# A change to a kernel

A Trainium2 kernel in Tile. Each change is traced through the code before it is run; then its result is given, and at the end why.

## The inputs

From the reference program:

~~~python
kernel_name = 'mk_conv_preact_d2_conv_nhwc192_2ff76a'
~~~

The reference program's inputs, by name, type and shape:

~~~text
x: float32 [4, 64, 64, 192]
L0_conv_in_proj_weight: float32 [768, 192]
L0_conv_out_proj_weight: float32 [192, 384]
L0_conv_x_proj_weight: float32 [4, 44, 384]
L0_conv_dt_projs_weight: float32 [4, 384, 12]
L0_conv_dt_projs_bias: float32 [4, 384]
L0_conv_A_logs: float32 [1536, 16]
L0_conv_Ds: float32 [1536]
L0_conv_out_norm_weight: float32 [384]
L0_conv_out_norm_bias: float32 [384]
L1_conv_W_in: float32 [192, 768]
L1_conv_conv_w: float32 [384, 1, 3, 3]
L1_conv_conv_b: float32 [384]
L1_conv_W_x: float32 [384, 44]
L1_conv_W_dt: float32 [12, 384]
L1_conv_b_dt: float32 [384]
L1_conv_A_log: float32 [384, 16]
L1_conv_D_param: float32 [384]
L1_conv_W_out: float32 [384, 192]
L1_conv_gamma: float32 [384]
L1_conv_beta: float32 [384]
~~~

## The kernel

This version passes the check below. Parts that the changes do not touch are left out, as marked.

~~~python
import math
from contextlib import ExitStack
import numpy as np
import concourse.bass as bass
import concourse.tile as tile
from concourse import mybir
from concourse._compat import with_exitstack
F32 = mybir.dt.float32
AF = mybir.ActivationFunctionType
ALU = mybir.AluOpType
NB, HW, CH = 4, 64, 192
L = HW * HW
DI, NS, DR, KD = 384, 16, 12, 4
ND = DI // 128
CB, NC2 = 96, 2
LC = 512
NCH = L // LC
NG = 2
NXD = DR + 2 * NS
NX = 64
NJ = LC // 128
SEG = 128
# ... lines 23 to 30 left out
class Layer:
    def __init__(self, tc, ctx, consts, second, w, scratch, alive=None):
# ... lines 33 to 35 left out
        self.ident, self.group, self.onesm, self.one = consts
        self.xg_dram, self.bc_pool = scratch
        self.n_xp = 1 if second else KD
        wp = ctx.enter_context(tc.tile_pool(name=f"w{second:d}", bufs=1))
# ... lines 40 to 43 left out
        self.w_xp = load("w_xp", [128, ND, self.n_xp, NXD])
        self.w_dt = load("w_dt", [DR, self.n_xp, DI])
        self.b_dt = load("b_dt", [128, self.n_xp, ND])
        self.gamma = load("gamma", [128, ND])
        self.beta = load("beta", [128, ND])
# ... lines 49 to 55 left out
        self.dsum = wp.tile([128, ND], F32, name=f"dsum_{second:d}")
# ... lines 57 to 64 left out
        self.ln_eps = wp.tile([128, 1], F32, name=f"ln_eps_{second:d}")
# ... lines 66 to 70 left out
    def run(self, src, dst):
        tc = self.tc
        with tc.tile_pool(name="u", bufs=1) as pu:
            self.u = pu.tile([128, ND, L], F32, name="u")
            self.project(src)
            with tc.tile_pool(name="y", bufs=1) as py:
                self.y = py.tile([128, ND, L], F32, name="y")
                self.scans()
                self.finish(src, dst)
# ... lines 80 to 91 left out
                xl = pl.tile([128, LC // 128, CH], F32, name="xl")
                nc.sync.dma_start(xl, src[t * LC : (t + 1) * LC, :].rearrange("(j p) c -> p j c", p=128))
                for i in range(NC2):
                    tp = pt.tile([CB, LC], F32, name="tp")
# ... lines 96 to 99 left out
            mv = ps.tile([CB, NC2, 2], F32, name="mv")
# ... lines 101 to 111 left out
            rs = ps.tile([CB, NC2], F32, name="rs")
# ... lines 113 to 119 left out
            def in_proj(e, t):
                pp = pm.tile([128, LC], F32, name="pp")
                for i in range(NC2):
                    nc.tensor.matmul(
                        pp,
                        w_in[:, i, e * 128 : (e + 1) * 128],
                        xT[:, i, t * LC : (t + 1) * LC],
                        start=(i == 0),
                        stop=(i == NC2 - 1),
                    )
                return pp
# ... lines 131 to 145 left out
                        cp = pm.tile([128, LC], F32, name="pp")
# ... lines 147 to 161 left out
                zg = pl.tile([128, ND, LC], F32, name="zg", bufs=2)
# ... lines 163 to 165 left out
    def scans(self):
        nc, tc, second = self.tc.nc, self.tc, self.second
        with ExitStack() as ctx:
# ... lines 169 to 193 left out
                xp = ps_x.tile([NXD, LC], F32, name="xp")
# ... lines 195 to 200 left out
                rows = self.bc_pool.tile([2 * NS, LC], F32, name="rows")
# ... lines 202 to 247 left out
            ready = prepare(*items[0])
            carry = {}
            for at, (k, c, first) in enumerate(items):
                ws = 0 if second else k
                dt, dtu, cum, rows = ready
                yp = [ps_y.tile([128, LC], F32, name="yp") for _ in range(ND)]
                for g in range(NS // NG):
# ... lines 255 to 266 left out
                    if second:
                        for i in range(NG):
                            n = g * NG + i
                            for d in range(ND):
                                nc.scalar.activation(
# ... lines 272 to 274 left out
                                    bias=self.ln_q,
                                    scale=self.A[:, ws, d, n : n + 1],
# ... lines 277 to 304 left out
                    if g == 1 and at + 1 < len(items):
                        ready = prepare(*items[at + 1])
                for d in range(ND):
                    to = view(self.y[:, d, :], k, c)
                    if k == 0 and not short:
                        nc.vector.scalar_tensor_tensor(
                            to, view(self.u[:, d, :], k, c), self.dsum[:, d : d + 1], fold(yp[d]), ALU.mult, ALU.add
                        )
                    else:
                        nc.vector.tensor_add(to, to, fold(yp[d]))
    def finish(self, src, dst):
        nc, tc = self.tc.nc, self.tc
        with ExitStack() as ctx:
            pool = lambda name, bufs, **k: ctx.enter_context(tc.tile_pool(name=name, bufs=bufs, **k))
            pl, pw = pool("fl", 2), pool("fw", 2)
            pm = pool("fm", 4, space=bass.MemoryType.PSUM)
            po = pool("fo", 4, space=bass.MemoryType.PSUM)
            nj = LC // 128
            w_out = ctx.enter_context(tc.tile_pool(name="fc", bufs=1)).tile([128, ND, CH], F32, name="w_out")
            nc.sync.dma_start(w_out, self.w["w_out"])
            for t in range(NCH):
                pos = lambda a: a[t * LC : (t + 1) * LC, :].rearrange("(j p) c -> p j c", p=128)
                zg = pl.tile([128, ND, LC], F32, name="zg")
                nc.sync.dma_start(zg, self.xg_dram[t])
                xl = pl.tile([128, nj, CH], F32, name="xl")
                nc.sync.dma_start(xl, pos(src))
                yt = self.y[:, :, t * LC : (t + 1) * LC]
                mean = pm.tile([128, LC], F32, name="mean", tag="m")
                for d in range(ND):
                    nc.tensor.matmul(mean, self.onesm, yt[:, d, :], start=(d == 0), stop=(d == ND - 1))
                dif = pw.tile([128, ND, LC], F32, name="dif")
                nc.vector.tensor_sub(dif, yt, bc(mean, 1, ND))
                sq = pw.tile([128, ND, LC], F32, name="sq")
                nc.scalar.activation(sq, dif, AF.Square)
                var = pm.tile([128, LC], F32, name="var", tag="m")
                for d in range(ND):
                    nc.tensor.matmul(var, self.onesm, sq[:, d, :], start=(d == 0), stop=(d == ND - 1))
                rs = pw.tile([128, LC], F32, name="rs")
                nc.scalar.activation(rs, var, AF.Sqrt, bias=self.ln_eps)
                nc.vector.reciprocal(rs, rs)
                nc.vector.tensor_mul(dif, dif, bc(rs, 1, ND))
                for d in range(ND):
                    nc.vector.tensor_scalar(
                        dif[:, d, :], dif[:, d, :], self.gamma[:, d : d + 1], self.beta[:, d : d + 1], ALU.mult, ALU.add
                    )
                nc.vector.tensor_mul(dif, dif, zg)
                ot = pw.tile([128, nj, CH], F32, name="ot")
                for j in range(nj):
                    op = po.tile([128, CH], F32, name="op")
                    for d in range(ND):
                        nc.tensor.matmul(
                            op,
                            dif[:, d, j * 128 : (j + 1) * 128],
                            w_out[:, d, :],
                            start=(d == 0),
                            stop=(d == ND - 1),
                        )
                    nc.vector.tensor_add(ot[:, j, :], op, xl[:, j, :])
                nc.sync.dma_start(pos(dst), ot)
class FirstLayer:
    def __init__(self, tc, ctx, consts, w, gate, dram):
        nc = tc.nc
# ... lines 367 to 373 stand in the diff
            nc.sync.dma_start(t, w[name])
            return t
        self.w_xp = load("w_xq2", [128, ND, 2, 2 * NX])
        self.w_dt = load("w_dtb", [DR + 1, KD, DI])
        self.gamma = load("gamma", [128, ND])
        self.beta = load("beta", [128, ND])
        self.A = load("A_log", [128, KD, ND, NS])
        nc.scalar.activation(self.A, self.A, AF.Exp)
        nc.vector.tensor_scalar_mul(self.A, self.A, -1.0)
        self.xbias = load("x_bias2", [2 * NX, 1])
        self.ln_eps = wp.tile([128, 1], F32, name="ln_eps_f")
# ... lines 385 to 398 stand in the diff
        stats = ps.tile([CB, NC2, NCH, nc.vector.BN_STATS_DIM], F32, name="stats")
        for t in range(NCH):
            xl = pl.tile([128, LC // 128, CH], F32, name="xl")
            nc.sync.dma_start(xl, src[t * LC : (t + 1) * LC, :].rearrange("(j p) c -> p j c", p=128))
            for i in range(NC2):
                tp = pt.tile([CB, LC], F32, name="tp")
                for j in range(LC // 128):
                    nc.tensor.transpose(tp[:, j * 128 : (j + 1) * 128], xl[:, j, i * CB : (i + 1) * CB], self.ident)
                nc.scalar.copy(xT[:, i, t * LC : (t + 1) * LC], tp)
                nc.vector.bn_stats(stats[:, i, t, :], tp)
        mv = ps.tile([CB, NC2, 2], F32, name="mv")
        for i in range(NC2):
            nc.vector.bn_aggr(mv[:, i, :], stats[:, i].rearrange("p t s -> p (t s)"))
        g1 = pt.tile([CB, 2 * NC2], F32, name="g1", tag="tp")
        nc.tensor.matmul(g1, self.group, mv.rearrange("p i s -> p (i s)"), start=True, stop=True)
        gs = ps.tile([CB, NC2, 2], F32, name="gs")
        nc.vector.tensor_copy(gs.rearrange("p i s -> p (i s)"), g1)
        dm = ps.tile([CB, NC2], F32, name="dm")
        nc.vector.tensor_sub(dm, mv[:, :, 0], gs[:, :, 0])
        nc.vector.tensor_mul(dm, dm, dm)
        g2 = pt.tile([CB, NC2], F32, name="g2", tag="tp")
        nc.tensor.matmul(g2, self.group, dm, start=True, stop=True)
        rs = ps.tile([CB, NC2], F32, name="rs")
        nc.vector.tensor_add(rs, gs[:, :, 1], g2)
        nc.scalar.activation(rs, rs, AF.Sqrt, bias=self.gn_eps[:CB])
        nc.vector.reciprocal(rs, rs)
        for i in range(NC2):
            nc.vector.tensor_scalar_mul(w_in[:, i, :], w_in[:, i, :], rs[:, i : i + 1])
        bp = pt.tile([128, 2 * ND], F32, name="bp", tag="tp")
        for e in range(2 * ND):
            for i in range(NC2):
                nc.tensor.matmul(
                    bp[:, e : e + 1],
                    w_in[:, i, e * 128 : (e + 1) * 128],
                    gs[:, i, 0:1],
                    start=(i == 0),
                    stop=(i == NC2 - 1),
                )
        nc.vector.tensor_scalar_mul(self.bias, bp, -1.0)
    def in_proj(self, pp, e, t):
        for i in range(NC2):
            self.tc.nc.tensor.matmul(
                pp,
                self.w_in[:, i, e * 128 : (e + 1) * 128],
                self.xT[:, i, t * LC : (t + 1) * LC],
                start=(i == 0),
# ... lines 445 to 501 stand in the diff
            pool = lambda name, bufs, **k: ctx.enter_context(tc.tile_pool(name=name, bufs=bufs, **k))
            p1, p2, p3, p7 = pool("b1", 1), pool("b2", 2), pool("b3", 3), pool("b7", 7)
            pk = pool("ca", 2)
            ps_y = pool("psy", 1, space=bass.MemoryType.PSUM)
            ps_x = pool("psx", 3, space=bass.MemoryType.PSUM)
            ps_m = pool("psm", 2, space=bass.MemoryType.PSUM)
            ident = self.ident
            n8 = LC // HW
            def along(ap, k):
                return ap if k < 2 else ap[:, ::-1]
            def last(ap, k):
                return ap[..., LC - 1 : LC] if k < 2 else ap[..., 0:1]
            def rows(tile_, dram, k, c):
                if k % 2 == 0:
                    return [(tile_, dram[c * LC : (c + 1) * LC, :].rearrange("(j p) e -> p j e", p=128))]
                v = dram.rearrange("(h w) e -> w h e", w=HW)[c * n8 : (c + 1) * n8]
                v = v.rearrange("(j s) h e -> s h j e", s=2)
                return [(tile_[s * HW : (s + 1) * HW], v[s]) for s in range(2)]
            def load(name, dram, k, c):
                t = p1.tile([128, NJ, DI], F32, name=name)
                for to, of in rows(t, dram, k, c):
                    nc.sync.dma_start(to, of)
                return t
            class Item:
                def __init__(self, k, c):
                    self.k, self.c = k, c
                    self.yold = None
                    r0 = k // 2 * NX
                    self.rows = xp_dram[k % 2][r0 : r0 + NX, c * LC : (c + 1) * LC]
                    self.dp = [None] * ND
                    self.first = c == (0 if k < 2 else NCH - 1)
                def load_rows(self):
                    self.xd = p2.tile([NX, LC], F32, name="xd")
                    nc.sync.dma_start(self.xd, self.rows)
                def turn_b(self):
                    self.bp = ps_m.tile([128, NJ, NS], F32, name="bp", tag="m")
                    for j in range(NJ):
                        part = self.xd[32:48, j * 128 : (j + 1) * 128]
                        nc.tensor.transpose(self.bp[:, j, :], part, ident[32:48, 32:48])
# ... lines 541 to 551 left out
                def exp(self):
                    nc.scalar.activation(self.e, self.e, AF.Exp, scale=-1.0)
                def plus(self):
                    self.wl = p1.tile([128, ND, LC], F32, name="wl")
                    nc.gpsimd.tensor_scalar(self.wl, self.e, 1.0, 1.0, ALU.add, ALU.mult)
                def minus(self):
                    self.dt = p2.tile([128, ND, LC], F32, name="dt")
                    nc.gpsimd.tensor_scalar(self.dt, self.wl, -1.0, 1.0, ALU.add, ALU.mult)
                def log(self):
                    nc.scalar.activation(self.wl, self.wl, AF.Ln)
                def rest(self):
                    nc.gpsimd.tensor_tensor(self.e, self.e, self.dt, ALU.subtract)
                def total(self):
                    nc.gpsimd.tensor_tensor(self.e, self.e, self.wl, ALU.add)
# ... lines 566 to 571 left out
                def turn(self, b):
# ... lines 573 to 575 left out
                    self.tp[b] = ps_m.tile([128, LC], F32, name="tp", tag="m")
# ... lines 577 to 581 left out
                def times_u(self, b):
                    part = slice(b * LC, (b + 1) * LC)
# ... lines 584 to 586 left out
                def steps(self):
# ... lines 588 to 599 left out
            w_dt, uT_dram, xp_dram = self.w_dt, self.uT_dram, self.xp_dram
# ... lines 601 to 605 left out
            flat = [(it, n) for it in items for n in range(NS)]
            N = len(flat)
# ... lines 608 to 617 left out
            def decay(g):
                it, n = flat[g]
                as_[g] = p3.tile([128, ND, LC], F32, name="a")
                for d in range(ND):
                    scale = self.A[:, it.k, d, n : n + 1]
# ... lines 623 to 665 left out
            def end_y(it, b):
                if b == 0:
                    it.yt = p1.tile([128, NJ, DI], F32, name="yt")
# ... lines 669 to 677 left out
                    zs[t] = p1.tile([128, ND, LC], F32, name="zg")
# ... lines 679 to 681 left out
            with tc.manual_schedule(engines={nc.tensor.engine, nc.scalar.engine, nc.vector.engine, nc.gpsimd.engine}):
                tc.keep_in_program_order(nc.scalar.preload_act_table_set("natural_log_exp_and_others"))
                plan = {}
                for i, it in enumerate(items):
                    for ahead, n, engine, f in it.steps():
                        if i < ahead:
                            f()
                        else:
                            plan.setdefault((i - ahead) * NS + n, []).append((engine, f))
                for t in range(NCH):
                    for e in range(ND):
                        plan.setdefault(t * NS + 13 + e, []).append(("pe", lambda t=t, e=e: gate_in(t, e)))
                        plan.setdefault(t * NS + 15 + e, []).append(("act", lambda t=t, e=e: gate_out(t, e)))
# ... lines 695 to 698 left out
                items[0].yold = load("yold", self.y_dram, items[0].k, items[0].c)
# ... lines 700 to 705 left out
                LAG = 3
                late = []
                for g in range(N + LAG + 1):
# ... lines 709 to 718 left out
                    adds = [[] for _ in range(ND)]
                    if it is not None:
                        for at, b in (((LAG, 1), 0), ((LAG, 2), 1), ((LAG + 1, 0), 2)):
                            if at[0] == n:
                                adds[at[1]].append((start_y, it, b))
                    ready = [x for x in late if x <= g - LAG and (n > LAG or x // NS < i)][:2]
                    for j, (x, b) in enumerate((x, b) for x in ready for b in range(ND)):
                        adds[j // len(ready)].append((add_y, x, b))
                    late = [x for x in late if x not in ready]
                    for d in range(ND):
                        if g < N:
                            scan(g, d)
                        if d == 1:
                            prepare(g, "dve")
                        if before is not None and (n, d) in ((LAG - 1, 2), (LAG, 0), (LAG, 1)):
                            end_y(before, {2: 0, 0: 1, 1: 2}[d])
                            if (n, d) == (LAG, 1) and it is not None and it.yold is None:
                                it.yold = load("yold", self.y_dram, it.k, it.c)
                        if g + 1 < N:
                            turn_x(g + 1, d)
                        for f, *a in adds[d]:
                            f(*a)
                    if g < N:
                        prepare(g, "pe")
                        c_product(g)
                        late.append(g)
                        prepare(g, "pool")
                        if n == 5 and i + 1 < len(items) and items[i + 1].k % 2 == it.k % 2:
# ... lines 747 to 817 stand in the diff
        if dram is not None:
            shapes = {"dt": [128, ND, LC], "cum": [128, ND, LC], "dtuT": [128, NJ, DI], "bT": [128, NJ, NS]}
            shapes["rows"] = [NS, LC]
            self.dram = {n: dram.tile(shape, F32, name=f"{n}_{name}") for n, shape in shapes.items()}
    def shapes(self):
        nb = self.width // 128
        return {"dt": [128, ND, self.width], "cum": [128, ND, self.width], "dtuT": [128, nb, DI], "bT": [128, nb, NS]}
    def pieces(self, name, t):
        if self.whole is None:
            return [(t, self.dram[name])]
        of, n, r = self.whole.dram[name], self.width // KD, []
        if name in ("dt", "cum"):
            to = t.rearrange("p d (h k w) -> p d h k w", h=2, w=n)
            of = of.rearrange("p d (h k w) -> p d h k w", h=2, w=SEG)
            for d in range(ND):
                for h in range(2):
                    r.append((to[:, d, h], of[:, d, h, :, h * (SEG - n) : h * (SEG - n) + n]))
            return r
        for k in range(KD):
            block, at = divmod(k * n, 128)
            lo = 0 if k < 2 else SEG - n
            r.append((t[at : at + n, block, :], of[lo : lo + n, k, :]))
        return r
    def c_pieces(self, lo, hi, t):
        if self.whole is None:
            return [(t, self.dram["rows"][lo, :])]
        n = self.width // KD
        to = t.rearrange("p (h n k w) -> p h n k w", h=2, n=hi - lo, k=2)
        of = self.whole.dram["rows"][lo:hi, :].rearrange("n (h k w) -> h k n w", h=2, w=SEG)
        at = lambda h: slice(h * (SEG - n), h * (SEG - n) + n)
        return [(to[:, h, :, k, :], of[h, k][:, at(h)]) for h in range(2) for k in range(2)]
def halves(t):
    return t.rearrange("... (h w) -> ... h w", h=2)
def scan_add(nc, to, a, b, first, backward):
    along = (lambda v: v[:, ::-1]) if backward else (lambda v: v)
    nc.vector.tensor_tensor_scan(along(to), along(a), along(b), first, ALU.mult, ALU.add)
class SecondLayer(FirstLayer):
    CLASSES = ((0, 1, 2 * SEG), (1, 4, SEG), (4, 8, SEG // 2), (8, 16, SEG // 4))
    def __init__(self, tc, ctx, consts, w, dram, alive):
        nc = tc.nc
        self.tc, self.w, self.alive, self.dram = tc, w, alive, dram
        self.ident, self.group, self.one = consts
        wp = ctx.enter_context(tc.tile_pool(name="ws", bufs=1))
        def load(name, shape):
            t = wp.tile(shape, F32, name=f"{name}_s")
            nc.sync.dma_start(t, w[name])
            return t
        self.w_xp = load("w_xq", [128, ND, 1, NX])
        self.w_dt = load("w_dtb", [DR + 1, 1, DI])
        self.gamma = load("gamma", [128, ND])
        self.beta = load("beta", [128, ND])
# ... lines 869 to 873 left out
        self.A_half = wp.tile([128, 1, ND, NS], F32, name="A_half_s")
        nc.vector.tensor_scalar_mul(self.A_half, self.A, 0.5)
        self.A_max = wp.tile([128, len(self.CLASSES), ND], F32, name="A_max_s")
        for i, (lo, hi, _) in enumerate(self.CLASSES):
            nc.vector.tensor_reduce(self.A_max[:, i], self.A[:, 0, :, lo:hi], mybir.AxisListType.X, ALU.max)
        self.xbias = load("x_bias", [NX, 1])
        self.ln_eps = wp.tile([128, 1], F32, name="ln_eps_s")
# ... lines 881 to 889 left out
        for at in (0, SEG, 3 * SEG - 1, 4 * SEG - 1):
# ... lines 891 to 896 left out
    def run(self, batches):
        ucs = [self.dram.tile([128, 2, ND, LC], F32, name=f"uc{b}") for b in range(len(batches))]
        self.project([(src, y, gate, uc) for (src, _, y, gate), uc in zip(batches, ucs)])
        chunks = []
        for b in range(len(ucs)):
            main, ext = (Chunk(f"{name}{b}", LC, self.dram) for name in "ME")
            chunks.append([main, ext, Chunk(f"S{b}", LC // 2, whole=main), Chunk(f"Q{b}", LC // 4, whole=main)])
        self.prepare(ucs, chunks)
        self.scans(chunks, [y for _, _, y, _ in batches])
        self.finish(batches)
    def project(self, batches):
        nc, tc = self.tc.nc, self.tc
        with ExitStack() as ctx:
            pool = lambda name, bufs, **k: ctx.enter_context(tc.tile_pool(name=name, bufs=bufs, **k))
            px, pl, ps, pg = pool("xT", 2), pool("ld", 3), pool("st", 2), pool("zg", 1)
            pm = pool("pm", 4, space=bass.MemoryType.PSUM)
            pt = pool("pt", 2, space=bass.MemoryType.PSUM)
            pq = pool("pq", 2, space=bass.MemoryType.PSUM)
            pc, pa, pu = pool("pad", 2), pool("acc", 3), pool("uh", 3)
            rows = LC // HW
            half = NCH // 2
            def normed(src):
                self.xT = px.tile([CB, NC2, L], F32, name="xT")
                self.w_in = ps.tile([CB, NC2, 2 * DI], F32, name="w_in")
                self.bias = ps.tile([128, 2 * ND], F32, name="bias")
                self.norm(src, pl, ps, pt)
                return self.xT, self.w_in, self.bias
            ready = normed(batches[0][0])
            for b, (_, y, gate, uc_dram) in enumerate(batches):
                xT, w_in, bias = ready
                uc = pg.tile([128, 2, ND, LC], F32, name="uc")
                def in_proj(e, t):
                    self.xT, self.w_in = xT, w_in
                    return self.in_proj(pm.tile([128, LC], F32, name="pp"), e, t)
                for e in range(ND):
# ... lines 932 to 936 left out
                    for t in range(NCH):
                        nc.scalar.activation(
# ... lines 939 to 941 left out
                            bias=bias[:, e : e + 1],
# ... lines 943 to 970 left out
                            du = pl.tile([128, NJ, 128], F32, name="du")
# ... lines 972 to 980 left out
                        zg = pl.tile([128, LC], F32, name="zg")
# ... lines 982 to 1000 left out
            def start(uc_dram, r):
                uc = p3.tile([128, ND, LC], F32, name="uc")
                nc.sync.dma_start(uc, uc_dram[:, r])
                xp = ps_x.tile([NX, LC], F32, name="xp")
                for d in range(ND):
                    nc.tensor.matmul(xp, self.w_xp[:, d, 0, :], uc[:, d, :], start=(d == 0), stop=(d == ND - 1))
                xd = p3.tile([NX, LC], F32, name="xd")
                nc.scalar.activation(xd, xp, AF.Identity, bias=self.xbias)
                e = p3.tile([128, ND, LC], F32, name="e")
                for d in range(ND):
                    nc.scalar.activation(e[:, d, :], dt_rows(xd, d), AF.Abs)
                nc.scalar.activation(e, e, AF.Exp, scale=-1.0)
                wl = p2.tile([128, ND, LC], F32, name="wl")
                dt = p3.tile([128, ND, LC], F32, name="dt")
                nc.gpsimd.tensor_scalar(wl, e, 1.0, 1.0, ALU.add, ALU.mult)
                nc.gpsimd.tensor_scalar(dt, wl, -1.0, 1.0, ALU.add, ALU.mult)
                nc.gpsimd.tensor_tensor(e, e, dt, ALU.subtract)
                nc.scalar.activation(wl, wl, AF.Ln)
                nc.gpsimd.tensor_tensor(e, e, wl, ALU.add)
                return uc, xd, e, dt
# ... lines 1021 to 1054 left out
                    tp = ps_t.tile([128, DI], F32, name="tp")
# ... lines 1056 to 1076 left out
    def scans(self, batches, ys):
        nc, tc = self.tc.nc, self.tc
        with ExitStack() as ctx:
# ... lines 1080 to 1085 left out
            LAG = 2
            HALF = LC // 2
# ... lines 1088 to 1092 left out
            N, PER = len(flat), len(flat) // len(batches)
# ... lines 1094 to 1101 left out
            def by_state(g, of, to, func, scale=1.0, bias=0.0):
# ... lines 1103 to 1115 left out
                A = self.A if scale == 1.0 else self.A_half
# ... lines 1117 to 1152 left out
            def scan(g, d):
# ... lines 1154 to 1158 left out
                if it.name[0] == "E":
                    for k in range(KD):
                        part = slice(k * SEG, (k + 1) * SEG)
                        scan_add(nc, h[:, d, part], a[:, d, part], x[:, part], ends[b][:, d, k : k + 1], k >= 2)
                    return
                for k in range(2):
                    part = slice(k * HALF, (k + 1) * HALF)
# ... lines 1166 to 1178 left out
            def add_y(g, b):
                it, states, _ = flat[g]
                w = it.width // KD
                for q in range(b * NJ, (b + 1) * NJ):
                    k, d = divmod(q, ND)
                    rows = slice(0, w) if k < 2 else slice(SEG - w, SEG)
                    for i in range(len(states)):
                        at = k // 2 * HALF + i * 2 * w + k % 2 * w
# ... lines 1187 to 1206 left out
            def end_y(b):
                y = p1.tile([128, NJ, DI], F32, name="ytm")
                for i in range(ND):
                    to = y.rearrange("p j e -> p (j e)")[:, i * LC : (i + 1) * LC]
# ... lines 1211 to 1223 left out
            def store_next():
                to, of = stores.pop(0)
                nc.gpsimd.dma_start(to, of, accum_op=ALU.add)
            with tc.manual_schedule(engines={nc.tensor.engine, nc.scalar.engine, nc.vector.engine, nc.gpsimd.engine}):
                tc.keep_in_program_order(nc.scalar.preload_act_table_set("exp_and_others"))
                for it in batches[0]:
# ... lines 1230 to 1239 left out
                for g in range(N + LAG + 1):
                    b, n = divmod(g, PER)
                    for at, i in ((4, 0), (6, 2), (7, 1), (8, 3)):
                        if n == at and b + 1 < len(batches):
                            load(batches[b + 1][i])
# ... lines 1245 to 1247 left out
                    for q in (g + 1, g + 2):
                        if q < N and (q - g == 2) == (len(flat[q][1]) == 4):
                            weight(q)
                            decay(q)
                    if n == 3 and 0 < b < len(batches):
                        start_y()
                    ready = [g - LAG] if LAG <= g < N + LAG else []
                    if n == LAG and b > 0:
                        ready = []
                    elif n == 3 and b > 0:
                        ready = [g - 3, g - 2]
                    for d in range(ND):
# ... lines 1260 to 1265 left out
                        for q in ready:
                            (ext_y if flat[q][0].name[0] == "E" else add_y)(q, d)
                    if g < N:
                        c_product(g)
                    if n == LAG and b > 0:
                        end_y(b - 1)
                while stores:
                    store_next()
@with_exitstack
def two_layer_vmamba(ctx: ExitStack, tc, x, out, ident, group, w0, w1):
    nc = tc.nc
    cp = ctx.enter_context(tc.tile_pool(name="const", bufs=1))
    dr = ctx.enter_context(tc.tile_pool(name="dram", bufs=1, space=bass.MemoryType.DRAM))
    bc_pool = ctx.enter_context(tc.tile_pool(name="rows", bufs=4, space=bass.MemoryType.DRAM))
    ident_t = cp.tile([128, 128], F32, name="ident")
    nc.sync.dma_start(ident_t, ident)
    group_t = cp.tile([CB, CB], F32, name="group")
    nc.sync.dma_start(group_t, group)
    onesm = cp.tile([128, 128], F32, name="onesm")
    nc.vector.memset(onesm, 1.0 / DI)
    one = cp.tile([128, 1], F32, name="one")
    nc.vector.memset(one, 1.0)
# ... lines 1288 to 1305 stand in the diff
    with tc.tile_pool(name="alive", bufs=1, space=bass.MemoryType.PSUM) as pa:
        row = pa.tile([1, 128], F32, name="row")
        nc.tensor.transpose(row, alive, ident_t)
        top = cp.tile([1, 1], F32, name="top_all")
        nc.vector.tensor_reduce(top, row, mybir.AxisListType.X, ALU.max)
        nc.vector.tensor_scalar(top, top, ALL_ZERO, None, ALU.is_gt)
        nc.vector.tensor_copy(flag, top)
    more = nc.values_load(flag, min_val=0, max_val=1, skip_runtime_bounds_check_because="it is 0 or 1")
    with tc.If(more > 0):
        with ExitStack() as c2:
            layer = Layer(tc, c2, consts, True, w1, (gate, bc_pool))
            for b in range(NB):
                layer.run(mid[b], out[b])
def _arrays(i):
    c = lambda a: np.ascontiguousarray(a)
    a = {name: np.asarray(v) for name, v in i.items()}
    order = list(range(DR)) + [DR + t * NS + n for n in range(NS) for t in range(2)]
    chan = lambda v: c(v.reshape(ND, 128).T)
    def layer(p, w_in, xp, w_dt, b_dt, a_log, d, w_out, gamma, beta):
        k = xp.shape[0]
        return {
            f"{p}w_in": c(w_in.reshape(NC2, CB, 2 * DI).transpose(1, 0, 2)),
            f"{p}w_xp": c(xp[:, order, :].reshape(k, NXD, ND, 128).transpose(3, 2, 0, 1)),
# ... lines 1329 to 1332 left out
            f"{p}w_out": c(w_out.reshape(ND, 128, CH).transpose(1, 0, 2)),
            f"{p}gamma": chan(gamma),
            f"{p}beta": chan(beta),
        }
    f, s = (lambda n: a["L0_conv_" + n]), (lambda n: a["L1_conv_" + n])
    r = {
        "x": c(a["x"].reshape(NB, L, CH)),
        "ident": np.eye(128, dtype=np.float32),
        "group": np.kron(np.eye(CB // 6), np.full((6, 6), 1 / 6)).astype(np.float32),
    }
    r |= layer(
# ... lines 1344 to 1346 left out
    r |= layer(
        "w1_", s("W_in"), s("W_x").T[None], s("W_dt").T[None], s("b_dt")[None],
        s("A_log"), s("D_param"), s("W_out"), s("gamma"), s("beta"),
    )
    xp = np.zeros((KD, NX, DI), np.float32)
    x0 = f("x_proj_weight")
    xp[:, :DR], xp[:, 32:48], xp[:, 48:] = x0[:, :DR], x0[:, DR : DR + NS], x0[:, DR + NS :]
    pairs = np.stack([np.concatenate([xp[i], xp[i + 2]]) for i in range(2)])
    r["w0_w_xq2"] = c(pairs.reshape(2, 2 * NX, ND, 128).transpose(3, 2, 0, 1))
    one = np.zeros((NX, 1), np.float32)
    one[DR] = 1
    r["w0_x_bias2"] = np.concatenate([one, one])
# ... lines 1359 to 1361 left out
    xp = np.zeros((NX, DI), np.float32)
    x1 = s("W_x").T
    xp[:DR], xp[32:48], xp[48:] = x1[:DR], x1[DR : DR + NS], x1[DR + NS :]
    r["w1_w_xq"] = c(xp.reshape(1, NX, ND, 128).transpose(3, 2, 0, 1))
    r["w1_x_bias"] = one
# ... lines 1367 to 1372 left out
def kernel(**inputs):
# ... lines 1374 to 1382 left out
    w0, w1 = ({n[3:]: v for n, v in aps.items() if n.startswith(p)} for p in ("w0_", "w1_"))
# ... lines 1384 to 1387 left out
~~~

## The check

Each version is built for the chip and then run in the instruction-level simulator with its race detector on. The run must end, and the outputs must be finite and agree with the reference within bounds. A version can fail by a data race, a semaphore race, a deadlock, NaN or inf, wrong values, a read of memory that it has not written, or a refusal by the build. The simulator fills memory that was never written with NaN and refuses most reads of bytes that still belong to an earlier tile. Tile gives a tile its slot at its first write; tiles of one tag take their slots in the order in which the code first writes them, while other ready work may be reordered; a deadlock over slots is found when the kernel is built.

## Change 1, to the kernel above

~~~diff
--- before.py
+++ after.py
@@ -367,7 +367,7 @@
         self.tc, self.w = tc, w
         self.ident, self.group, self.one = consts
         self.gate = gate
-        self.uT_dram, self.y_dram, self.xp_dram = dram
+        self.uT_dram, self.ys, self.xp_dram = dram
         wp = ctx.enter_context(tc.tile_pool(name="wf", bufs=1))
         def load(name, shape):
             t = wp.tile(shape, F32, name=f"{name}_f")
@@ -385,14 +385,41 @@
         nc.vector.memset(self.ln_eps, 1e-6)
         self.gn_eps = wp.tile([128, 1], F32, name="gn_eps_f")
         nc.vector.memset(self.gn_eps, GN_EPS)
-    def run(self, src, dst):
+        self.dsum = wp.tile([128, DI], F32, name="dsum_f")
+        with tc.tile_pool(name="d4", bufs=1) as pd:
+            d4 = pd.tile([128, KD, DI], F32, name="d4")
+            nc.sync.dma_start(d4, w["D_rows"].partition_broadcast(128))
+            nc.vector.tensor_add(self.dsum, d4[:, 0, :], d4[:, 1, :])
+            nc.vector.tensor_add(self.dsum, self.dsum, d4[:, 2, :])
+            nc.vector.tensor_add(self.dsum, self.dsum, d4[:, 3, :])
+    def run(self, srcs, dsts):
         with self.tc.tile_pool(name="xT", bufs=1) as px:
             self.xT = px.tile([CB, NC2, L], F32, name="xT")
             self.w_in = px.tile([CB, NC2, 2 * DI], F32, name="w_in")
             self.bias = px.tile([128, 2 * ND], F32, name="bias")
-            self.project(src)
-            self.scans()
-        self.finish([(src, dst, self.y_dram, self.gate)])
+            for b in range(len(srcs) + 1):
+                self.between([(srcs[b - 1], dsts[b - 1], self.ys[b - 1], self.gate)] if b else [], srcs[b : b + 1], b)
+                if b < len(srcs):
+                    self.y_dram = self.ys[b]
+                    self.scans()
+    def between(self, done, todo, b):
+        tc = self.tc
+        with ExitStack() as ctx:
+            pool = lambda name, bufs, **k: ctx.enter_context(tc.tile_pool(name=name, bufs=bufs, **k))
+            psum = lambda name, bufs: pool(name, bufs, space=bass.MemoryType.PSUM)
+            steps = []
+            if done:
+                sbuf = pool("fy", 8), pool("fz", 3), pool("fl", 2), pool("fs", 1), pool("fw", 2)
+                banks = (2, 2) if todo else (4, 4)
+                steps.append(self.finish_steps(done, sbuf, (psum("fm", banks[0]), psum("fo", banks[1])), pool("fc", 1)))
+            if todo:
+                banks = (2, 2) if done else (3, 4)
+                pm, pt = psum("pm", banks[0]), psum("pt", banks[1])
+                steps.append(self.project_steps(todo[0], self.ys[b], pool("ld", 2 if done else 3), pool("st", 1), pm, pt))
+            while steps:
+                for g in list(steps):
+                    if next(g, None) is None:
+                        steps.remove(g)
     def norm(self, src, pl, ps, pt):
         nc, xT, w_in = self.tc.nc, self.xT, self.w_in
         nc.sync.dma_start(w_in, self.w["w_in"])
@@ -445,57 +472,45 @@
                 stop=(i == NC2 - 1),
             )
         return pp
-    def project(self, src):
-        nc, tc = self.tc.nc, self.tc
-        with ExitStack() as ctx:
-            pool = lambda name, bufs, **k: ctx.enter_context(tc.tile_pool(name=name, bufs=bufs, **k))
-            pl, ps = pool("ld", 3), pool("st", 1)
-            pm = pool("pm", 3, space=bass.MemoryType.PSUM)
-            pt = pool("pt", 2, space=bass.MemoryType.PSUM)
-            pq = pool("pq", 2, space=bass.MemoryType.PSUM)
-            d4 = ps.tile([128, KD, DI], F32, name="d4")
-            nc.sync.dma_start(d4, self.w["D_rows"].partition_broadcast(128))
-            dsum = ps.tile([128, DI], F32, name="dsum")
-            nc.vector.tensor_add(dsum, d4[:, 0, :], d4[:, 1, :])
-            nc.vector.tensor_add(dsum, dsum, d4[:, 2, :])
-            nc.vector.tensor_add(dsum, dsum, d4[:, 3, :])
-            self.norm(src, pl, ps, pt)
-            xw = ps.tile([2 * NX, L], F32, name="xw")
-            rows = LC // HW
-            for t in range(NCH):
-                u = pl.tile([128, ND, LC], F32, name="u")
+    def project_steps(self, src, y, pl, ps, pm, pt):
+        nc = self.tc.nc
+        self.norm(src, pl, ps, pt)
+        yield True
+        xw = ps.tile([2 * NX, L], F32, name="xw")
+        rows = LC // HW
+        for t in range(NCH):
+            u = pl.tile([128, ND, LC], F32, name="u")
+            for e in range(ND):
+                pp = self.in_proj(pm.tile([128, LC], F32, name="pp"), e, t)
+                nc.scalar.activation(u[:, e, :], pp, AF.Identity, bias=self.bias[:, e : e + 1])
+            for j in range(NJ):
+                q = pt.tile([128, DI], F32, name="q", tag="tp")
                 for e in range(ND):
-                    pp = self.in_proj(pm.tile([128, LC], F32, name="pp"), e, t)
-                    nc.scalar.activation(u[:, e, :], pp, AF.Identity, bias=self.bias[:, e : e + 1])
-                ut = pl.tile([128, NJ, DI], F32, name="ut")
-                du = pl.tile([128, NJ, DI], F32, name="du")
-                for j in range(NJ):
-                    q = pq.tile([128, DI], F32, name="q")
-                    for e in range(ND):
-                        nc.tensor.transpose(
-                            q[:, e * 128 : (e + 1) * 128], u[:, e, j * 128 : (j + 1) * 128], self.ident
-                        )
-                    nc.scalar.copy(ut[:, j, :], q)
-                    nc.vector.tensor_mul(du[:, j, :], q, dsum)
-                at = lambda a: a[t * LC : (t + 1) * LC, :].rearrange("(j p) e -> p j e", p=128)
-                nc.sync.dma_start(at(self.uT_dram), ut)
-                nc.sync.dma_start(at(self.y_dram), du)
-                for by_col in range(2):
-                    xp = pm.tile([2 * NX, LC], F32, name="xp", tag="pp")
-                    for d in range(ND):
-                        nc.tensor.matmul(
-                            xp, self.w_xp[:, d, by_col, :], u[:, d, :], start=(d == 0), stop=(d == ND - 1)
-                        )
-                    if by_col:
-                        to = xw.rearrange("p (w h) -> p h w", h=HW)[:, t * rows : (t + 1) * rows, :]
-                        of = xp.rearrange("p (h w) -> p h w", w=HW)
-                        nc.vector.tensor_scalar(to, of, self.xbias, None, ALU.add)
-                    else:
-                        xh = pl.tile([2 * NX, LC], F32, name="xh")
-                        nc.vector.tensor_scalar(xh, xp, self.xbias, None, ALU.add)
-                        nc.sync.dma_start(self.xp_dram[0][:, t * LC : (t + 1) * LC], xh)
-            for c in range(NCH):
-                nc.sync.dma_start(self.xp_dram[1][:, c * LC : (c + 1) * LC], xw[:, c * LC : (c + 1) * LC])
+                    nc.tensor.transpose(q[:, e * 128 : (e + 1) * 128], u[:, e, j * 128 : (j + 1) * 128], self.ident)
+                ut = pl.tile([128, DI], F32, name="ut", bufs=3)
+                nc.scalar.copy(ut, q)
+                du = pl.tile([128, DI], F32, name="du", bufs=3)
+                nc.vector.tensor_mul(du, q, self.dsum)
+                at = slice(t * LC + j * 128, t * LC + (j + 1) * 128)
+                nc.sync.dma_start(self.uT_dram[at, :], ut)
+                nc.sync.dma_start(y[at, :], du)
+            for by_col in range(2):
+                xp = pm.tile([2 * NX, LC], F32, name="xp", tag="pp")
+                for d in range(ND):
+                    nc.tensor.matmul(
+                        xp, self.w_xp[:, d, by_col, :], u[:, d, :], start=(d == 0), stop=(d == ND - 1)
+                    )
+                if by_col:
+                    to = xw.rearrange("p (w h) -> p h w", h=HW)[:, t * rows : (t + 1) * rows, :]
+                    of = xp.rearrange("p (h w) -> p h w", w=HW)
+                    nc.vector.tensor_scalar(to, of, self.xbias, None, ALU.add)
+                else:
+                    xh = pl.tile([2 * NX, LC], F32, name="xh")
+                    nc.vector.tensor_scalar(xh, xp, self.xbias, None, ALU.add)
+                    nc.sync.dma_start(self.xp_dram[0][:, t * LC : (t + 1) * LC], xh)
+            yield True
+        for c in range(NCH):
+            nc.sync.dma_start(self.xp_dram[1][:, c * LC : (c + 1) * LC], xw[:, c * LC : (c + 1) * LC])
     def scans(self):
         nc, tc = self.tc.nc, self.tc
         with ExitStack() as ctx:
@@ -747,71 +762,93 @@
                             q = items[i + 1]
                             q.yold = load("yold", self.y_dram, q.k, q.c)
     def finish(self, batches):
-        nc, tc = self.tc.nc, self.tc
         with ExitStack() as ctx:
-            pool = lambda name, bufs, **k: ctx.enter_context(tc.tile_pool(name=name, bufs=bufs, **k))
-            py, pz, pl, ps, pw = pool("fy", 10), pool("fz", 10), pool("fl", 3), pool("fs", 2), pool("fw", 3)
-            pm = pool("fm", 4, space=bass.MemoryType.PSUM)
-            po = pool("fo", 4, space=bass.MemoryType.PSUM)
-            w_out = ctx.enter_context(tc.tile_pool(name="fc", bufs=1)).tile([128, ND, CH], F32, name="w_out")
-            nc.sync.dma_start(w_out, self.w["w_out"])
-            pos = lambda a, t: a[t * LC : (t + 1) * LC, :].rearrange("(j p) c -> p j c", p=128)
-            def start(y, gate):
-                yts, zgs = [], []
-                for t in range(NCH):
-                    yt = py.tile([128, NJ, DI], F32, name="yt")
-                    nc.sync.dma_start(yt, pos(y, t))
-                    yts.append(yt)
-                    zg = pz.tile([128, ND, LC], F32, name="zg")
-                    nc.sync.dma_start(zg, gate[t])
-                    nc.scalar.activation(zg, zg, AF.Silu)
-                    zgs.append(zg)
-                for lo, hi in ((0, 2), (2, NCH)):
-                    n = (hi - lo) * NJ
-                    mv = ps.tile([128, n, 2], F32, name=f"mv{lo}")
-                    for t in range(lo, hi):
-                        st = pw.tile([128, NJ, nc.vector.BN_STATS_DIM], F32, name="st")
-                        for j in range(NJ):
-                            nc.vector.bn_stats(st[:, j, :], yts[t][:, j, :])
-                            nc.vector.bn_aggr(mv[:, (t - lo) * NJ + j, :], st[:, j, :])
-                    rs = ps.tile([128, n], F32, name=f"rs{lo}")
-                    nc.scalar.activation(rs, mv[:, :, 1], AF.Sqrt, bias=self.ln_eps)
-                    nc.vector.reciprocal(rs, rs)
-                    for t in range(lo, hi):
-                        for j in range(NJ):
-                            i = (t - lo) * NJ + j
-                            part = yts[t][:, j, :]
-                            nc.gpsimd.tensor_scalar(part, part, mv[:, i, 0:1], rs[:, i : i + 1], ALU.subtract, ALU.mult)
-                return yts, zgs
-            ready = start(batches[0][2], batches[0][3])
-            for b, (src, dst, _, _) in enumerate(batches):
-                yts, zgs = ready
-                for t in range(NCH):
-                    yt, zg = yts[t], zgs[t]
-                    xl = pl.tile([128, NJ, CH], F32, name="xl")
-                    nc.sync.dma_start(xl, pos(src, t))
-                    v = pw.tile([128, ND, LC], F32, name="v")
-                    for d in range(ND):
-                        vp = pm.tile([128, LC], F32, name="vp")
-                        for j in range(NJ):
-                            nc.tensor.transpose(
-                                vp[:, j * 128 : (j + 1) * 128], yt[:, j, d * 128 : (d + 1) * 128], self.ident
-                            )
-                        nc.scalar.activation(
-                            v[:, d, :], vp, AF.Identity, bias=self.beta[:, d : d + 1], scale=self.gamma[:, d : d + 1]
-                        )
-                    nc.vector.tensor_mul(v, v, zg)
-                    ot = pw.tile([128, NJ, CH], F32, name="ot")
+            pool = lambda name, bufs, **k: ctx.enter_context(self.tc.tile_pool(name=name, bufs=bufs, **k))
+            sbuf = pool("fy", 14), pool("fz", 4), pool("fl", 3), pool("fs", 2), pool("fw", 3)
+            banks = [pool(name, 4, space=bass.MemoryType.PSUM) for name in ("fm", "fo")]
+            for _ in self.finish_steps(batches, sbuf, banks, pool("fc", 1)):
+                pass
+    def finish_steps(self, batches, sbuf, banks, pc):
+        nc = self.tc.nc
+        py, pz, pl, ps, pw = sbuf
+        pm, po = banks
+        w_out = pc.tile([128, ND, CH], F32, name="w_out")
+        nc.sync.dma_start(w_out, self.w["w_out"])
+        pos = lambda a, t: a[t * LC : (t + 1) * LC, :].rearrange("(j p) c -> p j c", p=128)
+        def start(y):
+            r = []
+            for t in range(NCH):
+                yt = py.tile([128, NJ, DI], F32, name="yt")
+                nc.sync.dma_start(yt, pos(y, t))
+                r.append([yt])
+            for lo, hi in ((0, 2), (2, NCH)):
+                n = (hi - lo) * NJ
+                mv = ps.tile([128, n, 2], F32, name=f"mv{lo}")
+                for t in range(lo, hi):
+                    st = pw.tile([128, NJ, nc.vector.BN_STATS_DIM], F32, name="st")
                     for j in range(NJ):
-                        op = po.tile([128, CH], F32, name="op")
-                        for d in range(ND):
-                            nc.tensor.matmul(
-                                op, v[:, d, j * 128 : (j + 1) * 128], w_out[:, d, :], start=(d == 0), stop=(d == ND - 1)
-                            )
-                        nc.vector.tensor_add(ot[:, j, :], op, xl[:, j, :])
-                    nc.sync.dma_start(pos(dst, t), ot)
-                    if t == NCH // 2 and b + 1 < len(batches):
-                        ready = start(batches[b + 1][2], batches[b + 1][3])
+                        nc.vector.bn_stats(st[:, j, :], r[t][0][:, j, :])
+                        nc.vector.bn_aggr(mv[:, (t - lo) * NJ + j, :], st[:, j, :])
+                rs = ps.tile([128, n], F32, name=f"rs{lo}")
+                nc.scalar.activation(rs, mv[:, :, 1], AF.Sqrt, bias=self.ln_eps)
+                nc.vector.reciprocal(rs, rs)
+                off = ps.tile([128, n], F32, name=f"off{lo}")
+                nc.vector.scalar_tensor_tensor(off, mv[:, :, 0], -1.0, rs, ALU.mult, ALU.mult)
+                for t in range(lo, hi):
+                    part = slice((t - lo) * NJ, (t - lo + 1) * NJ)
+                    r[t] += [rs[:, part], off[:, part]]
+            return r
+        def load_gate(gate, t):
+            zg = pz.tile([128, ND, LC], F32, name="zg")
+            nc.sync.dma_start(zg, gate[t])
+            nc.scalar.activation(zg, zg, AF.Silu)
+            return zg
+        def gated(zg, yt, rs, off):
+            for j in range(NJ):
+                part = yt[:, j, :]
+                nc.scalar.activation(part, part, AF.Identity, scale=rs[:, j : j + 1], bias=off[:, j : j + 1])
+            v = pw.tile([128, ND, LC], F32, name="v")
+            for d in range(ND):
+                vp = pm.tile([128, LC], F32, name="vp")
+                for j in range(NJ):
+                    nc.tensor.transpose(
+                        vp[:, j * 128 : (j + 1) * 128], yt[:, j, d * 128 : (d + 1) * 128], self.ident
+                    )
+                nc.scalar.activation(
+                    v[:, d, :], vp, AF.Identity, bias=self.beta[:, d : d + 1], scale=self.gamma[:, d : d + 1]
+                )
+            nc.vector.tensor_mul(v, v, zg)
+            return v
+        def out(src, dst, t, v):
+            xl = pl.tile([128, NJ, CH], F32, name="xl")
+            nc.sync.dma_start(xl, pos(src, t))
+            ot = pw.tile([128, NJ, CH], F32, name="ot")
+            for j in range(NJ):
+                op = po.tile([128, CH], F32, name="op")
+                for d in range(ND):
+                    nc.tensor.matmul(
+                        op, v[:, d, j * 128 : (j + 1) * 128], w_out[:, d, :], start=(d == 0), stop=(d == ND - 1)
+                    )
+                nc.vector.tensor_add(ot[:, j, :], op, xl[:, j, :])
+            nc.sync.dma_start(pos(dst, t), ot)
+        flat = [(b, t) for b in range(len(batches)) for t in range(NCH)]
+        zgs = [load_gate(batches[b][3], t) for b, t in flat[:2]]
+        ready = {0: start(batches[0][2])}
+        yield True
+        v = gated(zgs.pop(0), *ready[0][0])
+        for i, (b, t) in enumerate(flat):
+            if i + 2 < len(flat):
+                b2, t2 = flat[i + 2]
+                zgs.append(load_gate(batches[b2][3], t2))
+            if t == NCH // 2 and b + 1 < len(batches):
+                ready[b + 1] = start(batches[b + 1][2])
+            more = None
+            if i + 1 < len(flat):
+                b1, t1 = flat[i + 1]
+                more = gated(zgs.pop(0), *ready[b1][t1])
+            out(batches[b][0], batches[b][1], t, v)
+            v = more
+            yield True
 class Chunk:
     def __init__(self, name, width, dram=None, whole=None):
         self.name, self.width, self.whole = name, width, whole
@@ -1288,18 +1325,16 @@
     mid = [dr.tile([L, CH], F32, name=f"mid{b}") for b in range(NB)]
     gate = dr.tile([NCH, 128, ND, LC], F32, name="gate")
     consts = (ident_t, group_t, onesm, one)
-    y = dr.tile([L, DI], F32, name="y")
+    ys = [dr.tile([L, DI], F32, name=f"y{b}") for b in range(NB)]
     with ExitStack() as c0:
         uT = dr.tile([L, DI], F32, name="uT")
         xp = [dr.tile([2 * NX, L], F32, name=f"xp{i}") for i in range(2)]
-        layer = FirstLayer(tc, c0, (ident_t, group_t, one), w0, gate, (uT, y, xp))
-        for b in range(NB):
-            layer.run(x[b], mid[b])
+        layer = FirstLayer(tc, c0, (ident_t, group_t, one), w0, gate, (uT, ys, xp))
+        layer.run([x[b] for b in range(NB)], mid)
     alive = cp.tile([128, 1], F32, name="alive")
     nc.vector.memset(alive, -3.0e38)
     with ExitStack() as c1:
         gates = [gate] + [dr.tile([NCH, 128, ND, LC], F32, name=f"gate{b}") for b in range(1, NB)]
-        ys = [y] + [dr.tile([L, DI], F32, name=f"y{b}") for b in range(1, NB)]
         layer = SecondLayer(tc, c1, (ident_t, group_t, one), w1, dr, alive)
         layer.run([(mid[b], out[b], ys[b], gates[b]) for b in range(NB)])
     flag = cp.tile([1, 1], mybir.dt.int32, name="flag")
~~~

### Trace

1. The hunks in order.
 - `FirstLayer.__init__`: `dram` now unpacks to `self.ys`. `dsum` [128, 384] moves into pool `wf`, summed from `d4` in a short-lived pool.
 - `run`: takes all sources and destinations. One `xT`, `w_in` and `bias` serve four batches. `between` finishes batch b-1 while projecting batch b, then `scans` runs.
 - `between`: opens pools `fy fz fl fs fw fm fo fc pm pt ld st` and alternates two generators.
 - `project_steps`: `q` moves to tag `tp`. `ut` and `du` shrink to [128, 384] with `bufs=3`. The y destination is a parameter.
 - `finish` and `finish_steps`: the normalisation moves from GpSimd to a ScalarE Identity with `scale=rs`, `bias=off`. Gates are loaded two ahead, and `gated(i+1)` precedes `out(i)`.
 - Top level: `ys` holds four DRAM tiles, used by both layers.

2. Names. `self.y_dram` is no longer set in `__init__`. Does anything read it before it is set? `self.y_dram = self.ys[b]` stands directly before `self.scans()`, whose loads use it. `project_steps` gets `self.ys[b]` as `y`. `SecondLayer` has its own `__init__`, `run`, `project` and `scans`, and inherits `finish`. That needs `w`, `ident`, `gamma`, `beta` and `ln_eps`, all set there. `dsum` is read only in `project_steps`, which the second layer never calls. Closed.

3. `dsum`. `d4` is filled by DMA from `D_rows`, then three adds write `dsum`, the first covering it whole. Pool `d4` closes afterwards, while `dsum` lives in `wf`. The only later read is `nc.vector.tensor_mul(du, q, self.dsum)`: one PSUM input and one SBUF input, and an SBUF output. That is legal, as the Trainium skill's PSUM page allows VectorE at most one tensor input from PSUM.

4. Loop in `run`, b = 0..4.
 - b=0: the done list is `[]` and `srcs[0:1]` has one entry.
 - b=2: batch 1 is finished while batch 2 is projected.
 - b=4: `srcs[4:5]` is empty, so `self.ys[4]` is never evaluated, and batch 3 is finished.
 Each generator yields True until it ends, and `list(steps)` makes the removal safe. Project has 1 + 8 yields, then the eight `xp_dram[1]` stores. Finish has 1 + 8 yields. Both are exhausted before the ExitStack closes. No step is lost.

5. PSUM banks. With both parts, fm 2, fo 2, pm 2 and pt 2 make 8. First trip: 3 + 4 = 7. Last trip: 4 + 4 = 8. `vp` and `pp` are 2048 bytes; `q` is 1536, `op` 768 and `bp` 24, one bank each. Tags `tp` and `pp` carry everything in those two project pools (`g1`, `g2`, `bp`, `q`; `xp`). Exactly fits.

6. SBUF bytes per partition in the combined `between`.
 - `xT` 2·4096·4 = 32768, `w_in` 6144, `bias` 24: 38936.
 - `wf` about 11.6 KB including 1536 for `dsum`; constants about 1.5 KB.
 - `fy` 8·6144 = 49152, `fz` 18432, `fl` 6144, `fs` 512, `fw` 2·(96+6144+3072) = 18624, `fc` 2304: 95168.
 - `ld` 2·(3072+6144+2048) + 6·1536 = 31744.
 - `st` 16384 + about 430: about 16.8 KB.
 The total is about 195.7 KB, against about 208 KiB (212992 bytes) usable by the Trainium skill's SBUF page: roughly 17 KB spare. The last finish falls in size, since `fy`+`fz` go from 20 to 18 slots. `scans` carries 1536 bytes more; its pool totals depend on left-out lines, so that sum cannot be formed.

7. Slots of `yt`. `between` has one batch: 8 tiles, 8 slots. The second layer's `finish` has 14. At i=4 (t=4), tiles 0..4 have already been consumed by `gated`, because `gated` for t=4 was written at i=3. Tiles 5, 6, 7 are live, plus 8 new ones: 11 ≤ 14. The same holds for later batches. No cycle.

8. Other rotations. `zg`: before the loop 0 and 1 are loaded and 0 is consumed. At i, zg(i+2) is loaded while i+1 waits, so two are live against 3 or 4 slots. `v`: at i, `gated(i+1)` writes v(i+1) while v(i) awaits `out(i)`, and v(i-1) was read by the previous `out`. Two slots suffice. `rs` and `off`: one batch with `bufs=1`; in `finish`, batch b and b+1 overlap with `bufs=2`. Batch b+2's set is written at t=4 of batch b+1, after batch b ended. Could the slot waits form a loop between the two generators? They share no pool. Closed.

9. Normalisation values. `scalar_tensor_tensor(off, mv[:, :, 0], -1.0, rs, ALU.mult, ALU.mult)` gives -mean·rs. Identity then gives x·rs - mean·rs, equal to the old subtract-then-multiply up to rounding. Index: t=3 in group (2, 8) uses columns 4..7, the same places its `bn_aggr` wrote. t=7 uses 20..23 of 24. `ready[b1][t1]` is `[yt, rs, off]`, matching `gated`'s arguments. ScalarE takes [128,1] pointers for scale and bias by the Trainium skill's ScalarE page. The in-place form maps each element to itself. Correct.

10. Lookahead key. At i=7, b1=1, t1=0 needs `ready[1]`, set at i=4. At i=31 there is no successor; `more` is None and the loop ends. `zgs` holds exactly the next gate at every pop. Closed.

11. Reuse of `xT` and `w_in` over batches. norm(b) overwrites `xT` while late `gate_in` of scans(b-1) may still read it. Both are accesses of one Tile tile, so Tile's history gives a write-after-read edge. `w_in` is reloaded from DRAM before rescaling (`nc.sync.dma_start(w_in, self.w["w_in"])`), so the scale does not compound. `bias` is written whole before use. Sound.

12. DRAM. `gate` is single: batch b-1's gates are read in `between(b)` and rewritten by the following `scans`, again a tracked tile. Moving finish beside project puts project(b)'s write of y next to finish(b-1)'s read of y; a single `y` would serialise these two accesses, but `ys[b]` and `ys[b-1]` are different tiles. `uT` and `xp` are read by `scans`, and rewritten in the next projection under the same tracking. The second layer rewrites `ys` after the first layer's reads, with the same edge.

13. Projection shapes. For t=7, j=3, rows 3968..4095 are stored, each a [128, 384] slice. Over t and j all 4096 rows are written once, in the same `(j p)` order as before. Both xp directions keep their indices. `u` and `xh` have two slots, and each is consumed before the second successor. Closed.

14. ScalarE tables. Silu and Sqrt now sit among Identity calls before the `scans` preload. The ScalarE page says the back end puts a load before each activation that needs one. The printed lines show no activation relying on a table left from earlier code. Costs only time.

15. Weighing. No fault was met. The riskiest new access is y and gate use with two batches overlapped; it is closed by the separate `self.ys[b - 1]` and `self.ys[b]`, and by gates being rewritten only in `scans`, after `between` has traced its reads. The residue is the unformed `scans` space sum with 1536 added bytes. The forecast is that the version passes.

Verdict before the run: it passes the check (chance of passing: 88 in 100).

### Result

The version passed the check. It also gave the right result on a Trainium2 chip.

## Why change 1 passed

A near version deadlocked:

~~~text
DeadlockException: Deadlock detected!
Tile yt_25758 (needed by I-25759, InstDMACopy from kernel.py::784) is waiting for a slot of tag 'yt' (without tag= or offset=, a tile's tag is its name) of pool 'fy' (bufs=4); all of that tag's slots are held by yt_25738, yt_25743, yt_25748, yt_25753.
Tile zg_25760 (needed by I-25761, InstDMACopy from kernel.py::786) is waiting for a slot of tag 'zg' (without tag= or offset=, a tile's tag is its name) of pool 'fz' (bufs=4); all of that tag's slots are held by zg_25740, zg_25745, zg_25750, zg_25755.
[cut]
~~~

From that version to this one (the hunks that bear on the fault; 4 others are left out):

~~~diff
--- before.py
+++ after.py
@@ -403,6 +410,5 @@
             steps = []
             if done:
-                few = 4 if todo else 10
-                sbuf = pool("fy", few), pool("fz", few), pool("fl", 3), pool("fs", 2), pool("fw", 2)
+                sbuf = pool("fy", 8), pool("fz", 3), pool("fl", 2), pool("fs", 1), pool("fw", 2)
                 banks = (2, 2) if todo else (4, 4)
                 steps.append(self.finish_steps(done, sbuf, (psum("fm", banks[0]), psum("fo", banks[1])), pool("fc", 1)))
@@ -778,13 +776,10 @@
         nc.sync.dma_start(w_out, self.w["w_out"])
         pos = lambda a, t: a[t * LC : (t + 1) * LC, :].rearrange("(j p) c -> p j c", p=128)
-        def start(y, gate):
+        def start(y):
             r = []
             for t in range(NCH):
                 yt = py.tile([128, NJ, DI], F32, name="yt")
                 nc.sync.dma_start(yt, pos(y, t))
-                zg = pz.tile([128, ND, LC], F32, name="zg")
-                nc.sync.dma_start(zg, gate[t])
-                nc.scalar.activation(zg, zg, AF.Silu)
-                r.append([yt, zg])
+                r.append([yt])
             for lo, hi in ((0, 2), (2, NCH)):
                 n = (hi - lo) * NJ
@@ -804,5 +799,10 @@
                     r[t] += [rs[:, part], off[:, part]]
             return r
-        def gated(yt, zg, rs, off):
+        def load_gate(gate, t):
+            zg = pz.tile([128, ND, LC], F32, name="zg")
+            nc.sync.dma_start(zg, gate[t])
+            nc.scalar.activation(zg, zg, AF.Silu)
+            return zg
+        def gated(zg, yt, rs, off):
             for j in range(NJ):
                 part = yt[:, j, :]
@@ -833,14 +833,18 @@
             nc.sync.dma_start(pos(dst, t), ot)
         flat = [(b, t) for b in range(len(batches)) for t in range(NCH)]
-        ready = {0: start(*batches[0][2:])}
+        zgs = [load_gate(batches[b][3], t) for b, t in flat[:2]]
+        ready = {0: start(batches[0][2])}
         yield True
-        v = gated(*ready[0][0])
+        v = gated(zgs.pop(0), *ready[0][0])
         for i, (b, t) in enumerate(flat):
+            if i + 2 < len(flat):
+                b2, t2 = flat[i + 2]
+                zgs.append(load_gate(batches[b2][3], t2))
             if t == NCH // 2 and b + 1 < len(batches):
-                ready[b + 1] = start(*batches[b + 1][2:])
+                ready[b + 1] = start(batches[b + 1][2])
             more = None
             if i + 1 < len(flat):
                 b1, t1 = flat[i + 1]
-                more = gated(*ready[b1][t1])
+                more = gated(zgs.pop(0), *ready[b1][t1])
             out(batches[b][0], batches[b][1], t, v)
             v = more
~~~

The easiest place to break was the slot count of `yt` while two batches overlap. `start` writes `NCH` = 8 `yt` tiles before any `gated`. The second statistics group, `(2, NCH)`, takes one `Sqrt` over `mv` for tiles 2 to 7. None of those six can be normalised, transposed and released until all six are loaded, so fewer than six slots cannot work.

`pool("fy", 8)` holds all eight. `load_gate` keeps only two `zg` live against `pool("fz", 3)`.

The near version used `few = 4 if todo else 10` for both pools and loaded all eight gates in `start`. Its message shows pool `fy` (bufs=4) with four holders and a fifth `yt` waiting, and `fz` in the same state. The ids step by five, one turn of the near version's loop in `start`, so the holders are four successive tiles of one batch and the waiting tile is the next. Any such four include members of the second group: those wait for `rs`, `rs` waits for the missing tiles' statistics, and those tiles wait for a slot. Each `zg` is held until the `tensor_mul` in `gated`, behind the same `rs`.

The deciding rule comes from the code's group bounds, with the message confirming that the slots ran out.

The trace in hindsight. Steps 7 and 8 decided it: 8 `yt` tiles in 8 slots, and three live (tiles 5, 6 and 7) plus 8 new is 11 of 14; two `zg` of 3 or 4. Step 7 counted slots but did not name the six-tile `Sqrt` group as the minimum.

False: step 10, "holds exactly the next gate": `zgs` holds two at most pops, the next in front. Step 13, "`u` and `xh` have two slots": three for the first batch, as `2 if done else 3`. Both are harmless.

Steps 11 and 12 lean on left-out bodies of `gate_in` and `gate_out`; the unformed `scans` space sum in step 6 is settled by the build, and the chip run gave the right result.

To carry over. When a kernel's pool is shrunk so that two phases can overlap, count the tiles that one grouped statistic needs loaded before any of them can be released, and keep at least that many slots. Tiles used one at a time can be loaded just ahead of use.
